# A change to a kernel

A Trainium2 kernel in raw Bass. Each change is traced through the code before it is run; then its result is given, and at the end why.

## The inputs

From the reference program:

~~~python
kernel_name = 'mk_audio_tower_d1_tok_audfeat4096_r4_b67b80'
~~~

The reference program's inputs, by name, type and shape:

~~~text
x: float32 [32, 256, 256]
L0_tok_W_proj: float32 [1024, 1024]
L0_tok_b_proj: float32 [1024]
L0_tok_ln_g: float32 [1024]
L0_tok_ln_b: float32 [1024]
L0_tok_W_wgen: float32 [1024, 40]
L0_tok_b_wgen: float32 [40]
L0_tok_W_ff: float32 [1024, 1024]
L0_tok_b_ff: float32 [1024]
L0_attn_w_qkv: float32 [1536, 1024]
L0_attn_b_qkv: float32 [1536]
L0_attn_w_o: float32 [1024, 512]
L0_attn_b_o: float32 [1024]
L0_ffn_up: float32 [16, 64, 256]
L0_ffn_down: float32 [16, 256, 64]
L0_ffn_perm: int32 [1024]
~~~

## The kernel

This version passes the check below. Parts that the changes do not touch are left out, as marked.

~~~python
import concourse.bass as bass
from concourse import mybir
from contextlib import ExitStack
BATCH, FRAMES, CHANNELS, STRIDE = 32, 256, 256, 4
SEQ = FRAMES // STRIDE
D = CHANNELS * STRIDE
TOKENS = BATCH * SEQ
P = 128
KB = D // P
N = 512
CH = TOKENS // N
TILES = N // P
TAPS, CONV_HEADS = 5, 8
LOGITS = TAPS * CONV_HEADS
# ... lines 15 to 17 left out
FF_HEADS, FF_IN, FF_MID = 16, 64, 256
FFB = 2 * FF_MID // P
# ... lines 20 to 25 left out
UNITS = TILES * CONV_HEADS
def audio_tower(nc, x_t, w_proj, w_ff, w_gen, w_qkv_t, w_o_t, up, down, vecs, perm, *outs):
# ... lines 28 to 33 left out
    stat_s = nc.dram_tensor("stat_s", [2 * CH, 2, N], F32, kind="Internal").ap()
    band_s = nc.dram_tensor("band_s", [UNITS * BAND], F32, kind="Internal").ap()
    ctx = ExitStack()
    with ctx:
        base = (nc.sbuf_base + 63) // 64 * 64
        def place(name, shape, dt, at):
            return nc.alloc_sbuf_tensor_at(name, shape, dt, offset=base + at)
        def sem(name):
            return ctx.enter_context(nc.semaphore(name))
        KIB = 1024
        R1, R2, CONST = 0, 64 * KIB, 128 * KIB
        STAGE = CONST + 7 * KIB
        LNT = STAGE + 8 * KIB
        E = LNT + 10 * KIB
# ... lines 48 to 65 left out
        stage = place("stage", [P, 4, N], F32, STAGE)
# ... lines 67 to 110 left out
        xc_l = place("xc_l", [P, KB, N], F32R, E + 16 * KIB)
        qk = place("qk", [P, 2, N], F32, E + 32 * KIB)
        pr = place("pr", [P, 2, N], F32, E + 40 * KIB)
        pt = place("pt", [P, 2, N], F32, E + 44 * KIB)
        vo = place("vo", [P, N], F32, E + 52 * KIB)
        wo_h = place("wo_h", [P, PAIRS, D], F32R, R2)
        wo_l = place("wo_l", [P, PAIRS, D], F32R, R2 + 16 * KIB)
        vs_h = place("vs_h", [P, PAIRS, N], F32R, R1)
        vs_l = place("vs_l", [P, PAIRS, N], F32R, R1 + 8 * KIB)
        vs = place("vs", [P, PAIRS, N], F32, E + 16 * KIB)
        vs0 = place("vs0", [P, PAIRS, N], F32, LNT)
# ... lines 122 to 129 stand in the diff
        hg = place("hg", [P, 2 * KB, N], F32, R2 + 16 * KIB)
# ... lines 131 to 138 stand in the diff
        masks_ok = sem("masks_ok")
        stage_ld = [sem(f"stage_ld{i}") for i in range(4)]
        w_hi = sem("w_hi")
        w_lo_v = sem("w_lo_v")
        w_lo_g = sem("w_lo_g")
        wg_ok = sem("wg_ok")
        zero_ok, band_zeroed = sem("zero_ok"), sem("band_zeroed")
        a_ld = [sem(f"a_ld{k}") for k in range(KB)]
        a_hi, a_lo, a_used, a_mm, a_ev = (sem(s) for s in ("a_hi", "a_lo", "a_used", "a_mm", "a_ev"))
        a_st = [sem(f"a_st{g}") for g in range(2)]
        ln_pool, ln_mean, ln_d, ln_sq, ln_var, ln_std, ln_rstd = (
            sem(s) for s in ("ln_pool", "ln_mean", "ln_d", "ln_sq", "ln_var", "ln_std", "ln_rstd"))
        st_copied, mean_st, rstd_st = sem("st_copied"), sem("mean_st"), sem("rstd_st")
        b_ld, y_cent = sem("b_ld"), sem("y_cent")
        y_scaled, y_b, yr_hi, yr_lo, yr_used, lg_ev, lgt_mm = (
            sem(s) for s in ("y_scaled", "y_b", "yr_hi", "yr_lo", "yr_used", "lg_ev", "lgt_mm"))
        sm5, exp5, skewed = (sem(s) for s in ("sm5", "exp5", "skewed"))
        band_ld = [sem(f"band_ld{i}") for i in range(2)]
        yt_mm, at_mm, yt_ev, ar_ev = (
            sem(s) for s in ("yt_mm", "at_mm", "yt_ev", "ar_ev"))
        cv_mm, cv_hi, cv_lo, ff_mm, ff_ev, ff_add = (
            sem(s) for s in ("cv_mm", "cv_hi", "cv_lo", "ff_mm", "ff_ev", "ff_add"))
        res_ld = [sem(f"res_ld{i}") for i in range(2)]
        fo_st = [sem(f"fo_st{i}") for i in range(4)]
        c_ld, xc_sc, xc_hi, xc_lo, xc_used = (sem(s) for s in ("c_ld", "xc_sc", "xc_hi", "xc_lo", "xc_used"))
        v_mm, v_ev, qk_mm, q_ev, k_ev = (
            sem(s) for s in ("v_mm", "v_ev", "qk_mm", "q_ev", "k_ev"))
        s_mm, s_masked, s_max, s_sub, s_exp, s_sum, s_rec, s_norm = (
            sem(s) for s in ("s_mm", "s_masked", "s_max", "s_sub", "s_exp", "s_sum", "s_rec", "s_norm"))
        pt_mm, pt0_ev, pt1_ev, pv_mm, vo_ev, vo_st = (
            sem(s) for s in ("pt_mm", "pt0_ev", "pt1_ev", "pv_mm", "vo_ev", "vo_st"))
        vs_ld, vs_hi, vs_lo, vs_used, o_mm, o_ev = (
# ... lines 171 to 180 stand in the diff
                    e.wait_ge(s, c * per + k)
            else:
                e.wait_ge(s, c * per + k)
        def chunks(e, first, last, body):
            body(first)
            if last - first > 1:
                with e.Fori(first + 1, last) as c:
                    body(c)
# ... lines 189 to 193 left out
        def weight_units():
            units = []
# ... lines 196 to 199 left out
            for half in range(2):
                for k in range(KB):
                    cols = slice(half * N, half * N + N)
                    units.append((w_ff[k * P:(k + 1) * P, cols], wf_h[:, k, cols], wf_l[:, k, cols], "g"))
            for k in range(KB):
                units.append((w_qkv_t[k * P:(k + 1) * P, 2 * PART:3 * PART], wv_h[:, k, :], wv_l[:, k, :], "v"))
            for k in range(KB):
                for col, h, l, who in ((0, wq_h, wq_l, "g" if k < 4 else "v"), (1, wk_h, wk_l, "v")):
                    units.append((w_qkv_t[k * P:(k + 1) * P, col * PART:(col + 1) * PART],
                                  h[:, k, :], l[:, k, :], who))
            for half in range(2):
                for k in range(PAIRS):
                    cols = slice(half * N, half * N + N)
# ... lines 213 to 220 stand in the diff
            return units
        units = weight_units()
        U_PROJ, U_FF, U_V, U_QK, U_O, U_DN, U_UP, U_END = 0, 16, 32, 40, 56, 64, 68, 72
        lo_before = [[sum(1 for u in units[:n] if u[3] == who) for n in range(len(units) + 1)] for who in "vg"]
# ... lines 225 to 229 left out
        def unit_load(e, u):
# ... lines 231 to 233 left out
            src = units[u][0]
            if U_DN <= u < U_UP:
                for i in range(4):
                    e.dma_start(stage[:, u % 4, i * P:(i + 1) * P].rearrange("p (b d) -> p b d", b=2),
                                src[:, i]).then_inc(stage_ld[u % 4], 16)
            else:
                dst = stage[:, u % 4, :]
                if u >= U_UP:
                    for i in range(2):
                        for s in range(2):
                            e.dma_start(stage[64 * s:64 * s + 64, u % 4, i * FF_MID:(i + 1) * FF_MID],
                                        up[4 * (u - U_UP) + 2 * i + s]).then_inc(stage_ld[u % 4], 16)
                else:
                    e.dma_start(dst, src).then_inc(stage_ld[u % 4], 16)
        def slot_count(u):
            return sum(16 * (4 if v >= U_DN else 1) for v in range(u % 4, u + 1, 4))
        def unit_views(u):
            st = stage[:, u % 4, :]
            if u < U_DN:
# ... lines 253 to 276 stand in the diff
            pe.matmul(o, wh, xh, start=start, stop=False)
            pe.matmul(o, wh, xl, start=False, stop=False)
            return pe.matmul(o, wl, xh, start=False, stop=stop)
        def ln_sum_pool(g, L, blk):
            g.tensor_tensor(acc[:, :], blk(0), blk(1), ALU.add).then_inc(ln_pool, 1)
            for k in range(2, KB):
                since(g, ln_pool, L, 14, k - 1)
                g.tensor_tensor(acc[:, :], acc[:, :], blk(k), ALU.add).then_inc(ln_pool, 1)
# ... lines 285 to 288 left out
        def ln_center_dve(v, L, k, src, dst):
            if k == 0:
                since(v, ln_mean, L, 1, 1)
            v.tensor_tensor(dst, src, bank[LN_BANK][:, :], ALU.subtract).then_inc(ln_d, 1)
# ... lines 293 to 299 left out
        def ln_var_add(g, L, k):
            since(g, ln_sq, L, 8, k + 1)
            if k > 1:
                since(g, ln_pool, L, 14, 7 + k - 1)
            t = squares(L)
            g.tensor_tensor(vacc[:, :], t[:, 0, :] if k == 1 else vacc[:, :], t[:, k % 2, :],
                            ALU.add).then_inc(ln_pool, 1)
# ... lines 307 to 325 left out
        def stat_copy_act(act, L, S):
            since(act, mean_st, S - 1, 16, 16)
            since(act, ln_d, L - 1, 8, 8)
            since(act, ln_mean, L, 1, 1)
            act.activation(mean_t[:, :], bank[LN_BANK][:, :], ACT.Copy).then_inc(st_copied, 1)
# ... lines 331 to 336 left out
        def stat_square_act(act, L, k):
            since(act, ln_d, L, 8, k + 1)
            act.activation(sq[:, k % 2, :], sq[:, k % 2, :], ACT.Square).then_inc(ln_sq, 1)
        def stat_mean_pe(pe, L):
            since(pe, ln_pool, L, 14, 7)
            pe.matmul(bank[LN_BANK][:, :], mean_w[:, :], acc[:, :], start=True, stop=True).then_inc(ln_mean, 1)
        def stat_var_pe(pe, L, S, b=LN_BANK):
            since(pe, ln_pool, L, 14, 14)
            since(pe, st_copied, S, 1, 1)
            for t in range(TILES):
                tokens = vacc[:, :].rearrange("q (p t) -> q t p", t=TILES)[:, t, :]
                mm = pe.matmul(bank[b][:, t:t + 1], tokens, mean_w[:, 0:1],
                               start=True, stop=True)
            mm.then_inc(ln_var, 1)
        def stat_std_act(act, L, b=LN_BANK):
            since(act, ln_var, L, 1, 1)
            S = L - CH if isinstance(L, int) and L >= 2 * CH else L
            since(act, rstd_st, S - 1, 16, 16)
            act.activation(rstd4[:, :], bank[b][:, 0:TILES], ACT.Sqrt, bias=eps[:, 0:1]).then_inc(ln_std, 1)
        def stat_recip_dve(v, L):
            since(v, ln_std, L, 1, 1)
            v.reciprocal(rstd4[:, :], rstd4[:, :]).then_inc(ln_rstd, 1)
        block = ctx.enter_context(nc.Block())
        @block.sync
        def _(sp):
# ... lines 362 to 388 left out
            def b_load(n):
# ... lines 390 to 399 left out
                dst = db0 if n == 0 else db
# ... lines 401 to 403 left out
            def band_skew(n):
# ... lines 405 to 409 left out
                dst = band_s.rearrange("(u n) -> u n", u=UNITS)[:, 0:P * (P + 1)]
                dst = dst.rearrange("u (t n) -> t u n", t=P)[:, :, 0:TAPS]
                sp.dma_start(dst, wk5[:, :, :]).then_inc(skewed, 16)
            def band_load(n):
# ... lines 414 to 418 left out
                src = band_s.rearrange("(u n) -> u n", u=UNITS)[:, TAPS - 1:TAPS - 1 + P * P]
                src = src.rearrange("u (p n) -> p u n", p=P)
                dst = band0 if n == 0 else band
                for i in range(2):
                    part = slice(i * UNITS // 2, (i + 1) * UNITS // 2)
# ... lines 424 to 506 left out
            for c in range(CH):
# ... lines 508 to 511 left out
                for m in range(PAIRS):
# ... lines 513 to 515 left out
                    if c + 1 == CH and m == 0:
                        for u in range(U_O + 4, U_DN):
                            unit_load(sp, u)
                    if c + 1 == CH and m == 1:
                            h2_load(0)
                            for u in range(U_DN, U_UP):
                                unit_load(sp, u)
            vs_load(1)
            h2_load(1)
            for u in range(U_UP, U_END):
                unit_load(sp, u)
# ... lines 527 to 536 stand in the diff
                if c > 0:
                    stat_store(CH + c - 1, 0)
                for g in range(2):
                    sp.wait_ge(o_ev, 8 * c + 4 * g + 4)
                    sp.dma_start(h2_s[c][g * 4 * P:(g + 1) * 4 * P, :].rearrange("(k p) n -> p k n", p=P),
                                 h2[c % 2][:, 4 * g:4 * g + 4, :]).then_inc(o_st[c % 2][g], 16)
                if c > 0 and c + 1 < CH:
                    h2_load(c + 1)
                if c > 0:
                    stat_store(CH + c - 1, 1)
# ... lines 547 to 557 stand in the diff
                g.memset(t[:, :], value).then_inc(masks_ok, 1)
            g.wait_ge(masks_ok, 7)
            g.affine_select(out=ident[:, :], in_=ident[:, :], compare_op=ALU.not_equal, fill=1.0, base=0,
                            pattern=[[-1, P]], channel_multiplier=1).then_inc(masks_ok, 1)
            for s in range(P // SEQ):
                part = slice(s * SEQ, (s + 1) * SEQ)
                g.wait_ge(masks_ok, 8 + 3 * s)
                g.affine_select(out=valid[part, :], in_=valid[part, :], compare_op=ALU.is_ge, fill=0.0,
                                base=1 - TAPS, pattern=[[1, TAPS]], channel_multiplier=1).then_inc(masks_ok, 1)
                g.wait_ge(masks_ok, 9 + 3 * s)
                g.affine_select(out=maskf[part, part], in_=maskf[part, part], compare_op=ALU.is_gt, fill=0.0,
                                base=0, pattern=[[1, SEQ]], channel_multiplier=-1).then_inc(masks_ok, 1)
                g.wait_ge(masks_ok, 10 + 3 * s)
                g.memset(negs[part, part], MASKED).then_inc(masks_ok, 1)
            g.wait_ge(masks_ok, 14)
            g.tensor_copy(masked[:, :], maskf[:, :]).then_inc(masks_ok, 1)
            for part in range(2):
                g.wait_ge(masks_ok, 15 + part)
                g.affine_select(out=fold[:, :], in_=fold[:, :], compare_op=ALU.not_equal, fill=1.0,
                                base=-part * LOGITS, pattern=[[-1, LOGITS]], channel_multiplier=1).then_inc(masks_ok, 1)
# ... lines 578 to 589 left out
            for k in range(1, KB):
                g.wait_ge(ln_sq, 8 * (CH - 1) + k + 1)
                g.wait_ge(ln_pool, 14 * (CH - 1) + 7 + k - 1)
                g.tensor_tensor(vacc[:, :], d3[:, 0, :] if k == 1 else vacc[:, :], d3[:, k, :],
                                ALU.add).then_inc(ln_pool, 1)
# ... lines 595 to 597 left out
            def b_add(c, m):
                since(g, ff_ev, c, 8, m + 1)
                since(g, res_ld[m % 2], c, 64, 16 * (m // 2 + 1))
                g.tensor_tensor(fo[m % 4][:, :], fo[m % 4][:, :], res[:, m % 2, :], ALU.add).then_inc(ff_add, 1)
# ... lines 602 to 615 left out
            for u in range(U_V, U_O):
                if units[u][3] == "g":
                    unit_lo(g, u)
            with g.Fori(1, CH) as n:
                c_sum(n)
                ln_var_pool(g, n + CH)
                since(g, ln_rstd, n + CH, 1, 1)
                for k in range(KB):
                    g.tensor_tensor(dc[:, k, :], dc[:, k, :], rstd[:, :], ALU.mult).then_inc(xc_sc, 1)
            g.wait_ge(v_mm, 4 * CH)
# ... lines 626 to 634 stand in the diff
                for k in range(1, SUM_SPLIT):
                    g.wait_ge(o_ev, 8 * c + k + 1)
                    stat_sum_pool(g, 2 * CH + c, k, lambda i: h2[c % 2][:, i, :])
            def gather(n, ks=range(KB)):
                for half in range(2):
# ... lines 640 to 688 stand in the diff
            def a_high(c, k):
                since(act, a_ld[k], c, 16, 16)
                released(act, c - 1, k, KB, a_used, a_mm)
                act.activation(xa_h[:, k, :], xs[:, k, :], ACT.Copy).then_inc(a_hi, 1)
# ... lines 693 to 698 left out
            act.activation(wg[:, :, 0, :], wg_raw[:, :, :], ACT.Copy).then_inc(wg_ok, 1)
# ... lines 700 to 724 left out
            def y_base(n, k):
# ... lines 726 to 728 left out
                src, dst = (db0, yb0) if isinstance(n, int) and n == 0 else (db, yb)
                act.activation(dst[:, k, :], src[:, k, :], ACT.Identity,
                               bias=vec[:, LN_B + k:LN_B + k + 1]).then_inc(y_b, 1)
            def y_high(n, k):
                since(act, yr_used, n, 8, k - 1)
                src = db0 if isinstance(n, int) and n == 0 else db
# ... lines 735 to 804 left out
            def b_step(c, ahead):
                first = isinstance(c, int) and c == 0
# ... lines 807 to 868 left out
            def vs_high(c, ks):
                for k in ks:
                    since(act, vs_ld, c, 16, 16)
                    released(act, c - 1, k, PAIRS, vs_used, o_mm)
                    src = vs0 if c == 0 else vs
                    act.activation(vs_h[:, k, :], src[:, k, :], ACT.Copy).then_inc(vs_hi, 1)
# ... lines 875 to 878 left out
            def c_step(c, ahead):
# ... lines 880 to 906 left out
                if not ahead:
                    for u in range(U_O + 4, U_DN):
                        unit_hi(act, u)
                c_pt(c, 2, PT_BANK if ahead else PT_LAST[0])
                c_softmax_exp(c, 3)
                if ahead:
# ... lines 913 to 919 stand in the diff
                if not ahead:
                    c_vals(c, 3)
            chunks(act, 0, CH - 1, lambda c: c_step(c, True))
            c_step(CH - 1, False)
            def xd_high(n, k):
                since(act, xd_sc, n, 8, k + 1)
                since(act, up_mm, n - 1, 32, 4 * k + 4)
                act.activation(xd_h[:, k, :], dd[:, k, :], ACT.Copy).then_inc(xd_hi, 1)
            for c in range(CH):
                if c > 0:
                    L = 2 * CH + c - 1
# ... lines 931 to 937 left out
                else:
                    for half in range(2):
                        act.wait_ge(o_st[0][half], 16 * (CH // 2))
                    xd_high(0, 0)
                    xd_high(0, 1)
                if c > 0:
                    stat_std_act(act, L, VAR_BANK)
                if c + 1 < CH:
                    vs_high(c + 1, [PAIRS - 1])
                if c == 1:
                    for u in range(U_UP, U_END):
# ... lines 949 to 977 stand in the diff
                since(v, a_hi, c, 8, k + 1)
                v.tensor_tensor(xa_l[:, k, :], xs[:, k, :], xa_h[:, k, :].bitcast(F32),
                                ALU.subtract).then_inc(a_lo, 1)
            for k in range(KB):
# ... lines 982 to 986 left out
            v.tensor_tensor(wg[:, :, 1, :], wg_raw[:, :, :], wg[:, :, 0, :].bitcast(F32), ALU.subtract).then_inc(wg_ok, 1)
# ... lines 988 to 997 left out
            def y_center(n, k):
# ... lines 999 to 1001 left out
                v.tensor_tensor(t[:, k, :], t[:, k, :], mt[:, :], ALU.subtract).then_inc(y_cent, 1)
            def y_scale(n, k):
                since(v, y_cent, n, 8, k + 1)
                t = db0 if isinstance(n, int) and n == 0 else db
                v.scalar_tensor_tensor(out=t[:, k, :], in0=t[:, k, :], scalar=vec[:, LN_G + k:LN_G + k + 1],
                                       in1=rt[:, :], op0=ALU.mult, op1=ALU.mult).then_inc(y_scaled, 1)
# ... lines 1008 to 1012 left out
            def y_low(n, k):
                since(v, y_b, n, 8, k + 1)
                since(v, yr_hi, n, 8, k + 1)
                src = yb0 if isinstance(n, int) and n == 0 else yb
                v.tensor_tensor(yr_l[:, k % 2, :], src[:, k, :], yr_h[:, k % 2, :].bitcast(F32),
                                ALU.subtract).then_inc(yr_lo, 1)
            def gates(n):
                since(v, lgt_mm, n, 1, 1)
                since(v, skewed, n - 1, 16, 16)
                per = [P, UNITS, TAPS]
# ... lines 1023 to 1106 left out
            def c_softmax_in(c, m):
                for j in range(2):
                    i = 2 * m + j + 1
                    S = bank[4 + j]
# ... lines 1111 to 1148 left out
            def o_low(c, ks):
                for k in ks:
                    since(v, vs_hi, c, 4, k + 1)
                    src = vs0 if c == 0 else vs
# ... lines 1153 to 1185 left out
            def o_evac(c, ms):
                for m in ms:
                    v.wait_ge(o_ld[c % 2][m // 4], 16 * (c // 2 + 1))
                    v.wait_ge(o_mm, 8 * c + m + 1)
                    v.scalar_tensor_tensor(out=h2[c % 2][:, m, :], in0=bank[m][:, :],
                                           scalar=vec[:, B_O + m:B_O + m + 1], in1=h2[c % 2][:, m, :],
                                           op0=ALU.add, op1=ALU.add).then_inc(o_ev, 1)
            def o_sum(c):
                for m in range(SUM_SPLIT, KB):
                    v.wait_ge(o_ev, 8 * c + m + 1)
                    v.wait_ge(ln_pool, 14 * (2 * CH + c) + m - 1)
                    v.tensor_tensor(acc[:, :], acc[:, :], h2[c % 2][:, m, :], ALU.add).then_inc(ln_pool, 1)
            def o_center(c, ks):
                for k in ks:
# ... lines 1200 to 1226 stand in the diff
                if c > 0:
                    o_center(c - 1, range(4))
                o_evac(c, A_GROUPS[0])
                for k in range(4, KB) if c > 0 else ():
                    o_center(c - 1, [k])
                    if c == CH - 1:
                        d_prep(0, [k - 4])
# ... lines 1234 to 1236 left out
                if c == CH - 1:
                    xd_low(0, 0)
                    xd_low(0, 1)
                o_evac(c, A_GROUPS[2])
                if c + 1 < CH:
                    o_low(c + 1, [PAIRS - 1])
                o_sum(c)
# ... lines 1244 to 1284 stand in the diff
            def a_group(c, g, k):
                ms = A_GROUPS[g]
                if k == 0:
                    since(pe, a_ev, c - 1, 8, ms[-1] + 1)
                    if g == 2 and isinstance(c, int) and c == CH - 1:
                        pe.wait_ge(st_copied, c)
                    elif g == 2:
# ... lines 1292 to 1296 left out
                for m in ms:
                    cols = slice(m * P, (m + 1) * P)
                    mm = split3(pe, bank[m][:, :], (wp_h[:, k, cols], wp_l[:, k, cols]),
                                (xa_h[:, k, :], xa_l[:, k, :]), k == 0, k == KB - 1)
                    if k == KB - 1:
                        mm.then_inc(a_mm, 1)
                if g == 2 and k < KB - 1:
                    mm.then_inc(a_used, 1)
# ... lines 1305 to 1320 left out
            def gate_block(n, k):
# ... lines 1322 to 1327 left out
                for whole in (True, False) if k == 0 else (False, True):
                    if whole:
                        mm = pe.matmul(bank[7][0:2 * LOGITS, :], wg[:, k, :, :], yr_h[:, k % 2, :],
                                       start=k == 0, stop=k == KB - 1)
                    else:
                        mm = pe.matmul(bank[7][0:LOGITS, :], wg[:, k, 0, :], yr_l[:, k % 2, :],
                                       start=False, stop=False)
                mm.then_inc(yr_used, 1)
            def gate_turn(n):
                for t in range(TILES):
                    mm = pe.matmul(bank[gate_turn_bank(n)][:, t * LOGITS:(t + 1) * LOGITS],
                                   lg[:, t * P:(t + 1) * P], fold[0:2 * LOGITS, :], start=True, stop=True)
                mm.then_inc(lgt_mm, 1)
            def turn(n, h):
                first = isinstance(n, int) and n == 0
# ... lines 1343 to 1353 left out
                for t in range(TILES):
                    mm = pe.transpose(bank[YT_BANK + h % 2][:, t * P:(t + 1) * P], y[:, h, t * P:(t + 1) * P],
# ... lines 1356 to 1361 left out
                for t in range(TILES):
                    mm = pe.transpose(bank[AT_BANK + h % 2][:, t * P:(t + 1) * P], b[:, h * TILES + t, :],
                                      ident[:, :])
                mm.then_inc(at_mm, 1)
            def conv(n, h):
# ... lines 1367 to 1372 left out
                for t in range(TILES):
                    cols = slice(t * P, (t + 1) * P)
                    mm = pe.matmul(bank[CV_BANK + h % 2][:, cols], yt[:, h % 2, cols], ar[:, h % 2, cols],
                                   start=True, stop=True)
                mm.then_inc(cv_mm, 1)
            def ff_group(c, g, k):
# ... lines 1379 to 1383 left out
                for m in ms:
                    cols = slice(m * P, (m + 1) * P)
                    mm = split3(pe, bank[m][:, :], (wf_h[:, k, cols], wf_l[:, k, cols]),
# ... lines 1387 to 1389 left out
            def b_step(c, ahead):
                first = isinstance(c, int) and c == 0
# ... lines 1392 to 1450 left out
            def c_values(c, ts, beside=None):
# ... lines 1452 to 1459 left out
                for k in range(KB):
# ... lines 1461 to 1465 left out
                    for t in ts:
                        cols = slice(t * P, (t + 1) * P)
                        mm = split3(pe, bank[t][:, :], (xc_h[:, k, cols], xc_l[:, k, cols]),
# ... lines 1469 to 1471 left out
            def c_qk(c, m, beside=None):
                first = isinstance(c, int) and c == 0
# ... lines 1474 to 1479 left out
                for k in range(KB):
# ... lines 1481 to 1484 left out
                    for i, (wh, wl) in enumerate(((wq_h, wq_l), (wk_h, wk_l))):
                        mm = split3(pe, bank[i][:, :], (wh[:, k, cols], wl[:, k, cols]),
# ... lines 1487 to 1493 left out
            def c_scores(c, m):
# ... lines 1495 to 1498 left out
                for t in range(TILES):
                    cols = slice(t * P, (t + 1) * P)
                    for j, r in enumerate(heads):
                        mm = pe.matmul(bank[4 + j][:, cols], qk[r, 0, cols], qk[r, 1, cols], start=True, stop=True)
                        if t == TILES - 1:
                            mm.then_inc(s_mm, 1)
            def c_turn(c, m, banks=PT_BANK):
                for j in range(2):
# ... lines 1507 to 1510 left out
                    for t in range(TILES):
                        cols = slice(t * P, (t + 1) * P)
                        mm = pe.transpose(bank[banks[j]][:, cols], pr[:, j, cols], ident[:, :])
                    mm.then_inc(pt_mm, 1)
            def c_mix(c, m, js=(0, 1)):
                for j in js:
# ... lines 1517 to 1519 left out
                    for t in range(TILES):
                        cols = slice(t * P, (t + 1) * P)
                        mm = pe.matmul(bank[7][:, cols], vv[:, t, m * P:(m + 1) * P], pt[:, j, cols],
# ... lines 1523 to 1555 left out
            def o_group(c, g, k):
# ... lines 1557 to 1567 left out
                for m in ms:
                    cols = slice(m * P, (m + 1) * P)
                    mm = split3(pe, bank[m][:, :], (wo_h[:, k, cols], wo_l[:, k, cols]),
# ... lines 1571 to 1573 left out
                if g == 2 and k < PAIRS - 1:
                    mm.then_inc(vs_used, 1)
# ... lines 1576 to 1602 left out
            def ff_up(c, a, blk):
                if blk == 0:
                    since(pe, xd_lo, c, 8, a + 1)
                since(pe, gelu_ok, c, 32, 4 * a + 2 * blk - 2)
                cols = slice(blk * P, (blk + 1) * P)
                halves = [slice(FF_IN * j, FF_IN * (j + 1)) for j in range(2)]
                passes = ((up_h, xd_h), (up_h, xd_l), (up_l, xd_h))
                for n, (w, x) in enumerate(passes):
                    for j, r in enumerate(halves):
                        mm = pe.matmul(bank[2 * blk + j][:, :], w[r, a, cols], x[r, a, :],
# ... lines 1613 to 1638 stand in the diff
                if blk == VAR_BANK // 2:
# ... lines 1640 to 1647 stand in the diff
TURN_AFTER = [6, 8]
# ... lines 1649 to 1658 stand in the diff
    return 0 if isinstance(n, int) and n == 0 else 7
def kernel(**inputs):
    import numpy as np
    import concourse.bacc as bacc
# ... lines 1663 to 1682 left out
    for name, v in arrays.items():
        v = np.ascontiguousarray(v)
        given[name] = v
        args.append(nc.dram_tensor(name, v.shape, mybir.dt.from_np(v.dtype), kind="ExternalInput").ap())
    for c in range(CH):
        args.append(nc.dram_tensor(f"out_{c}", (D, N), mybir.dt.float32, kind="ExternalOutput").ap())
# ... lines 1689 to 1692 left out
~~~

## The check

Each version is built for the chip and then run in the instruction-level simulator with its race detector on. The run must end, and the outputs must be finite and agree with the reference within bounds. A version can fail by a data race, a semaphore race, a deadlock, NaN or inf, wrong values, a read of memory that it has not written, or a refusal by the build. The simulator fills memory that was never written with NaN and refuses most reads of bytes that still belong to an earlier tile.

## Change 1, to the kernel above

~~~diff
--- before.py
+++ after.py
@@ -122,8 +122,10 @@
         h2 = [place(f"h2_{i}", [P, KB, N], F32, E + 32 * i * KIB) for i in range(2)]
         up_h = place("up_h", [P, KB, FF_MID], F32R, R1 + 16 * KIB)
         up_l = place("up_l", [P, KB, FF_MID], F32R, R1 + 24 * KIB)
-        dn_h = place("dn_h", [P, KB * FFB, P], F32R, R1 + 32 * KIB)
-        dn_l = place("dn_l", [P, KB * FFB, P], F32R, R1 + 48 * KIB)
+        at = R1 + 32 * KIB
+        dn_h = place("dn_h", [P, KB * 2 * len(SPLIT), P], F32R, at) if SPLIT else None
+        dn_l = place("dn_l", [P, KB * 2 * len(SPLIT), P], F32R, at + 8 * KIB * len(SPLIT)) if SPLIT else None
+        dn_f = place("dn_f", [P, KB * 2 * len(PLAIN), P], F32, at + 16 * KIB * len(SPLIT)) if PLAIN else None
         gt = place("gt", [P, FFB, N], F32, R2)
         g_h = place("g_h", [P, FFB, N], F32R, R2 + 8 * KIB)
         g_l = place("g_l", [P, FFB, N], F32R, R1)
@@ -131,8 +133,8 @@
         dd = place("dd", [P, KB, N], F32, R2 + 48 * KIB)
         xd_h = place("xd_h", [P, KB, N], F32R, E)
         xd_l = place("xd_l", [P, KB, N], F32R, E + 16 * KIB)
-        mtd = place("mtd", [P, N], F32, E + 48 * KIB)
-        rtd = place("rtd", [P, N], F32, E + 50 * KIB)
+        mtd = [place(f"mtd{i}", [P, N], F32, at) for i, at in enumerate((E + 48 * KIB, R1 + 8 * KIB))]
+        rtd = [place(f"rtd{i}", [P, N], F32, at) for i, at in enumerate((E + 50 * KIB, R1 + 10 * KIB))]
         bank = [ctx.enter_context(nc.psum_tensor(f"bank{i}", [P, N], F32)) for i in range(8)]
         LN_BANK = 6
         const_ld = sem("const_ld")
@@ -171,10 +173,12 @@
             sem(s) for s in ("vs_ld", "vs_hi", "vs_lo", "vs_used", "o_mm", "o_ev"))
         o_ld = [[sem(f"o_ld{i}{g}") for g in range(2)] for i in range(2)]
         o_st = [[sem(f"o_st{i}{g}") for g in range(2)] for i in range(2)]
-        d_ld, d_cent = sem("d_ld"), sem("d_cent")
-        g_ld, xd_sc, xd_hi, xd_lo = (sem(s) for s in ("g_ld", "xd_sc", "xd_hi", "xd_lo"))
-        up_mm, gelu_ok, g_hi, g_lo, g_used, d_ev, d_st, dn_zero = (
-            sem(s) for s in ("up_mm", "gelu_ok", "g_hi", "g_lo", "g_used", "d_ev", "d_st", "dn_zero"))
+        d_ld, d_cent = [sem(f"d_ld{i}") for i in range(2)], sem("d_cent")
+        xd_sc, xd_hi, xd_lo = (sem(s) for s in ("xd_sc", "xd_hi", "xd_lo"))
+        g_ld = [[sem(f"g_ld{i}{k}") for k in range(KB)] for i in range(2)]
+        d_st = [sem(f"d_st{k}") for k in range(KB)]
+        up_mm, gelu_ok, g_hi, g_lo, g_used, d_ev, dn_zero = (
+            sem(s) for s in ("up_mm", "gelu_ok", "g_hi", "g_lo", "g_used", "d_ev", "dn_zero"))
         def since(e, s, c, per, k):
             if isinstance(c, int):
                 if c * per + k > 0:
@@ -213,8 +217,7 @@
                     units.append((w_o_t[k * P:(k + 1) * P, cols], wo_h[:, k, cols], wo_l[:, k, cols], "g"))
             for head in range(0, FF_HEADS, 4):
                 src = down[head:head + 4].rearrange("h (b p) d -> p h b d", p=P)
-                sl = slice(2 * head, 2 * head + 8)
-                units.append((src, dn_h[:, sl, :], dn_l[:, sl, :], "g"))
+                units.append((src, None, None, "g"))
             for k in range(0, KB, 2):
                 src = up[2 * k:2 * k + 4].rearrange("(a s) d m -> (s d) a m", s=2)
                 units.append((src, up_h[:, k:k + 2, :], up_l[:, k:k + 2, :], "g"))
@@ -253,24 +256,28 @@
                 return [(st, units[u][1], units[u][2])]
             if u >= U_UP:
                 return [(st.rearrange("p (a m) -> p a m", a=2), units[u][1], units[u][2])]
-            v4 = st.rearrange("p (a s b d) -> p a s b d", a=2, s=2, b=2)
-            out_views = []
-            for s in range(2):
-                h, l = (t.rearrange("p (a s b) (c d) -> p a s b c d", a=2, s=2, c=2)[:, :, s, :, s, :]
-                        for t in (units[u][1], units[u][2]))
-                out_views.append((v4[:, :, s], h, l))
-            return out_views
+            return [(dn_stage(u, s), dn_part(dn_h, SPLIT, u, s), dn_part(dn_l, SPLIT, u, s)) for s in SPLIT]
+        def dn_stage(u, s):
+            return stage[:, u % 4, :].rearrange("p (a s b d) -> p a s b d", a=2, s=2, b=2)[:, :, s]
+        def dn_part(t, kinds, u, s):
+            per = 4 * len(kinds)
+            part = t[:, per * (u - U_DN):per * (u - U_DN + 1), :]
+            return part.rearrange("p (a s b) (c d) -> p a s b c d", a=2, b=2, c=2)[:, :, kinds.index(s), :, s, :]
         def unit_hi(act, u):
             act.wait_ge(stage_ld[u % 4], slot_count(u))
-            for i, (st, h, _) in enumerate(unit_views(u)):
+            for st, h, _ in unit_views(u):
                 ins = act.activation(h, st, ACT.Copy)
+            if U_DN <= u < U_UP and not SPLIT:
+                ins = act.activation(dn_part(dn_f, PLAIN, u, 0), dn_stage(u, 0), ACT.Copy)
             ins.then_inc(w_hi, 1)
         def unit_lo(e, u):
             e.wait_ge(w_hi, u + 1)
             e.wait_ge(stage_ld[u % 4], slot_count(u))
             s = w_lo_v if units[u][3] == "v" else w_lo_g
-            for i, (st, h, l) in enumerate(unit_views(u)):
+            for st, h, l in unit_views(u):
                 ins = e.tensor_tensor(l, st, h.bitcast(F32), ALU.subtract)
+            if U_DN <= u < U_UP and 1 in PLAIN:
+                ins = e.tensor_copy(dn_part(dn_f, PLAIN, u, 1), dn_stage(u, 1))
             ins.then_inc(s, 1)
         def split3(pe, o, w_hl, x_hl, start, stop):
             (wh, wl), (xh, xl) = w_hl, x_hl
@@ -527,10 +534,12 @@
             def d_stat_load(n):
                 sp.wait_ge(mean_st, 16 * (CH + n + 1))
                 sp.wait_ge(rstd_st, 16 * (CH + n + 1))
-                if n > 0:
-                    sp.wait_ge(xd_sc, 8 * n)
-                sp.dma_start(mtd[:, :], stat_s[CH + n, 0].partition_broadcast(P)).then_inc(d_ld, 16)
-                sp.dma_start(rtd[:, :], stat_s[CH + n, 1].partition_broadcast(P)).then_inc(d_ld, 16)
+                if n == 1:
+                    sp.wait_ge(o_mm, 8 * CH)
+                if n >= 2:
+                    sp.wait_ge(xd_sc, 8 * (n - 1))
+                sp.dma_start(mtd[n % 2][:, :], stat_s[CH + n, 0].partition_broadcast(P)).then_inc(d_ld[n % 2], 16)
+                sp.dma_start(rtd[n % 2][:, :], stat_s[CH + n, 1].partition_broadcast(P)).then_inc(d_ld[n % 2], 16)
             for c in range(CH):
                 if 1 <= c < CH - 1:
                     vs_load(c + 1)
@@ -547,11 +556,12 @@
                 if c == 1:
                     d_stat_load(0)
             d_stat_load(1)
+            d_stat_load(2)
             stat_store(2 * CH - 1, 0)
             stat_store(2 * CH - 1, 1)
-            for n in range(2, CH):
-                d_stat_load(n)
-            sp.wait_ge(d_st, 16 * KB * CH)
+            d_stat_load(3)
+            for k in range(KB):
+                sp.wait_ge(d_st[k], 16 * CH)
         @block.gpsimd
         def _(g):
             for t, value in ((ident, 0.0), (mean_w, 1.0 / D), (eps, EPS), (valid, 1.0), (maskf, 1.0), (negs, OTHER), (fold, 0.0)):
@@ -626,9 +636,9 @@
             for u in range(U_O, U_DN):
                 unit_lo(g, u)
             g.wait_ge(qk_mm, 8 * CH)
-            g.memset(dn_h[:, :, :].bitcast(F32), 0.0).then_inc(dn_zero, 1)
-            g.memset(dn_l[:, :, :].bitcast(F32), 0.0).then_inc(dn_zero, 1)
-            g.wait_ge(dn_zero, 2)
+            for part in [x[:, :, :].bitcast(F32) for x in (dn_h, dn_l) if SPLIT] + [dn_f[:, :, :] for _ in PLAIN[:1]]:
+                g.memset(part, 0.0).then_inc(dn_zero, 1)
+            g.wait_ge(dn_zero, DN_PARTS)
             for u in range(U_DN, U_UP):
                 unit_lo(g, u)
             def o_sum(c):
@@ -640,49 +650,41 @@
                     g.wait_ge(o_st[n % 2][half], 16 * (n // 2 + 1))
                 if n == 1:
                     g.wait_ge(o_mm, 8 * CH)
-                    g.wait_ge(g_ld, 16 * KB)
-                if n >= 2:
-                    g.wait_ge(d_st, 16 * KB * (n - 1))
                 for k in ks:
+                    if n >= 2:
+                        g.wait_ge(d_st[k], 16 * (n - 1))
                     g.indirect_dma_start(out=hg[:, hg_block(n) + k, :], out_offset=None, in_=h2_s[n],
                                          in_offset=bass.IndirectOffsetOnAxis(ap=rows[:, k:k + 1], axis=0))\
-                     .then_inc(g_ld, 16)
+                     .then_inc(g_ld[n % 2][k], 16)
             def scatter(c, k):
                 g.wait_ge(d_ev, 8 * c + k + 1)
                 g.indirect_dma_start(out=outs[c],
                                      out_offset=bass.IndirectOffsetOnAxis(ap=rows[:, k:k + 1], axis=0),
-                                     in_=hg[:, hg_block(c) + k, :], in_offset=None).then_inc(d_st, 16)
+                                     in_=hg[:, hg_block(c) + k, :], in_offset=None).then_inc(d_st[k], 16)
             g.wait_ge(const_ld, 32)
             o_sum(0)
             for c in range(1, CH):
                 if c == 2:
                     gather(0, range(4))
                 if c == 3:
-                    g.wait_ge(g_ld, 64)
                     gather(0, range(4, KB))
                 ln_var_pool(g, 2 * CH + c - 1)
                 o_sum(c)
                 if c == 1:
                     for u in range(U_UP, U_END):
                         unit_lo(g, u)
-            def d_scale(n, k):
-                g.wait_ge(d_cent, 8 * n + k + 1)
-                g.tensor_tensor(dd[:, k, :], dd[:, k, :], rtd[:, :], ALU.mult).then_inc(xd_sc, 1)
             gather(1)
-            for c in range(CH):
-                if c > 0 and c + 1 < CH:
-                    gather(c + 1)
-                for a in range(KB + 1):
-                    if c == 0:
-                        for k in STAT_AT.get(a, ()):
-                            if k > 0:
-                                ln_var_add(g, 3 * CH - 1, k)
-                    if c + 1 < CH:
-                        for k in XD_PREP.get(a, ()):
-                            d_scale(c + 1, k)
-                    if a > 0:
-                        scatter(c, a - 1)
-            g.wait_ge(d_st, 16 * KB * CH)
+            for s in range(CH * KB + 1):
+                k = s - STAT_FROM
+                if 0 < k < KB:
+                    ln_var_add(g, 3 * CH - 1, k)
+                if s > 0:
+                    scatter((s - 1) // KB, (s - 1) % KB)
+                n, k = divmod(s - GATHER_AFTER, KB)
+                if 0 <= n < CH - 2:
+                    gather(n + 2, [k])
+            for k in range(KB):
+                g.wait_ge(d_st[k], 16 * CH)
         @block.scalar
         def _(act):
             act.dma_start(wg_raw[:, :, :], w_gen.rearrange("(k p) n -> p k n", p=P)).then_inc(wg_ok, 16)
@@ -913,7 +915,7 @@
                     c_qk(c + 1, 0)
                 c_vals(c, 2)
                 if not ahead:
-                    act.wait_ge(dn_zero, 2)
+                    act.wait_ge(dn_zero, DN_PARTS)
                     for u in range(U_DN, U_UP):
                         unit_hi(act, u)
                 c_pt(c, 3, PT_BANK if ahead else PT_LAST[1])
@@ -949,29 +951,32 @@
                         unit_hi(act, u)
             def gelus(c, a):
                 for i in range(FFB):
-                    since(act, up_mm, c, 32, 4 * a + i + 1)
-                    since(act, g_lo, c, 32, 4 * a + i - 3)
+                    act.wait_ge(up_mm, 32 * c + 4 * a + i + 1)
+                    if 4 * (8 * c + a) >= 4:
+                        if i % 2 in SPLIT:
+                            act.wait_ge(g_lo, halves_done(8 * c + a - 1, i))
+                        else:
+                            act.wait_ge(g_used, 4 * (8 * c + a - 1) + i + 1)
                     act.activation(gt[:, i, :], bank[i][:, :], ACT.Gelu).then_inc(gelu_ok, 1)
-                    since(act, gelu_ok, c, 32, 4 * a + i + 1)
-                    since(act, g_used, c, 32, 4 * a + i - 3)
-                    act.activation(g_h[:, i, :], gt[:, i, :], ACT.Copy).then_inc(g_hi, 1)
-            def d_step(c, ahead):
-                first = isinstance(c, int) and c == 0
-                for a in range(KB):
-                    gelus(c, a)
-                    if first:
-                        if a == 2:
-                            stat_copy_act(act, 3 * CH - 1, 2 * CH - 1)
-                        for k in STAT_AT.get(a - 1, ()):
-                            stat_square_act(act, 3 * CH - 1, k)
-                        for k in XD_FIRST.get(a, ()):
-                            xd_high(0, k)
-                if first:
-                    for k in STAT_AT[KB - 1]:
-                        stat_square_act(act, 3 * CH - 1, k)
-                    stat_std_act(act, 3 * CH - 1)
-            chunks(act, 0, CH - 1, lambda c: d_step(c, True))
-            d_step(CH - 1, False)
+                    if i % 2 in SPLIT:
+                        act.wait_ge(gelu_ok, 32 * c + 4 * a + i + 1)
+                        if 8 * c + a > 0:
+                            act.wait_ge(g_used, 4 * (8 * c + a - 1) + i + 1)
+                        act.activation(g_h[:, i, :], gt[:, i, :], ACT.Copy).then_inc(g_hi, 1)
+            L = 3 * CH - 1
+            for s in range(CH * KB):
+                gelus(s // KB, s % KB)
+                for k in XD_FIRST.get(s, ()):
+                    xd_high(0, k)
+                n, k = divmod(s - PREP_AFTER, KB)
+                if 0 <= n < CH - 1:
+                    xd_high(n + 1, k)
+                if s == 2:
+                    stat_copy_act(act, L, 2 * CH - 1)
+                if 0 <= s - STAT_FROM < KB:
+                    stat_square_act(act, L, s - STAT_FROM)
+                if s == STAT_FROM + KB:
+                    stat_std_act(act, L)
         @block.vector
         def _(v):
             def a_low(c, k):
@@ -1200,27 +1205,22 @@
                     stat_center(v, 2 * CH + c, CH + c, k, h2[c % 2][:, k, :])
             def d_prep(n, ks):
                 for k in ks:
-                    if k == 0 and isinstance(n, int) and n == 0:
-                        v.wait_ge(g_ld, 64)
-                        v.wait_ge(d_ld, 32)
-                    elif k == 0:
-                        since(v, g_ld, n, 16 * KB, 16 * KB)
-                        since(v, d_ld, n, 32, 32)
-                    elif k == 4 and isinstance(n, int) and n == 0:
-                        v.wait_ge(g_ld, 128)
-                    since(v, xd_lo, n - 1, 8, k + 1)
-                    since(v, xd_hi, n - 1, 8, k + 1)
-                    if isinstance(n, int):
-                        dst, src, mean = dd[:, k, :], hg[:, hg_block(n) + k, :], mtd[:, :]
-                    else:
-                        dst, src, mean = dd[:, k:k + 1, :], hg[:, bass.ds(hg_block(n) + k, 1), :], mtd[:, :].unsqueeze(1)
-                    v.tensor_tensor(dst, src, mean, ALU.subtract).then_inc(d_cent, 1)
-                for k in ks if isinstance(n, int) and n == 0 else ():
-                    v.wait_ge(d_cent, k + 1)
-                    v.tensor_tensor(dd[:, k, :], dd[:, k, :], rtd[:, :], ALU.mult).then_inc(xd_sc, 1)
+                    v.wait_ge(g_ld[n % 2][k], 16 * (n // 2 + 1))
+                    v.wait_ge(d_ld[n % 2], 32 * (n // 2 + 1))
+                    if n > 0:
+                        v.wait_ge(xd_lo, 8 * (n - 1) + k + 1)
+                        v.wait_ge(xd_hi, 8 * (n - 1) + k + 1)
+                    v.tensor_tensor(dd[:, k, :], hg[:, hg_block(n) + k, :], mtd[n % 2][:, :],
+                                    ALU.subtract).then_inc(d_cent, 1)
+                for k in ks:
+                    d_scale(n, k)
+            def d_scale(n, k):
+                v.wait_ge(d_cent, 8 * n + k + 1)
+                v.tensor_tensor(dd[:, k, :], dd[:, k, :], rtd[n % 2][:, :], ALU.mult).then_inc(xd_sc, 1)
             def xd_low(n, k):
                 since(v, xd_sc, n, 8, k + 1)
                 since(v, xd_hi, n, 8, k + 1)
+                since(v, up_mm, n - 1, 32, 4 * k + 4)
                 v.tensor_tensor(xd_l[:, k, :], dd[:, k, :], xd_h[:, k, :].bitcast(F32),
                                 ALU.subtract).then_inc(xd_lo, 1)
             for c in range(CH):
@@ -1244,41 +1244,38 @@
                 if 0 < c < CH - 1:
                     stat_recip_dve(v, 2 * CH + c - 1)
             def d_add(c, a):
-                since(v, g_used, c, 32, 4 * a + 4)
-                if isinstance(c, int):
-                    dst, src = hg[:, hg_block(c) + a, :], bank[4 + a % 2][:, :]
-                else:
-                    dst, src = hg[:, bass.ds(hg_block(c) + a, 1), :], bank[4 + a % 2][:, :].unsqueeze(1)
-                v.tensor_tensor(dst, src, dst, ALU.add).then_inc(d_ev, 1)
-            def d_step(c, ahead):
-                first = isinstance(c, int) and c == 0
-                for a in range(KB):
-                    for i in range(FFB):
-                        since(v, g_hi, c, 32, 4 * a + i + 1)
-                        v.tensor_tensor(g_l[:, i, :], gt[:, i, :], g_h[:, i, :].bitcast(F32),
-                                        ALU.subtract).then_inc(g_lo, 1)
-                    if a >= 1:
-                        d_add(c, a - 1)
-                    elif not first:
-                        d_add(c - 1, KB - 1)
-                    if first:
-                        o_center(CH - 1, STAT_AT.get(a, ()))
-                        for k in XD_FIRST.get(a, ()):
-                            xd_low(0, k)
-                        d_prep(0, [k + 2 for k in XD_FIRST.get(a, ()) if k + 2 < KB])
-                        if a == 0:
-                            stat_recip_dve(v, 3 * CH - 2)
-                    if ahead:
-                        d_prep(c + 1, XD_PREP.get(a, ()))
-                        for k in XD_SPLIT.get(a, ()):
-                            since(v, xd_sc, c + 1, 8, k + 1)
-                            since(v, up_mm, c, 32, 4 * k + 4)
-                            v.tensor_copy(xd_h[:, k, :], dd[:, k, :]).then_inc(xd_hi, 1)
-                            xd_low(c + 1, k)
-                if first:
+                v.wait_ge(g_used, 32 * c + 4 * a + 4)
+                dst = hg[:, hg_block(c) + a, :]
+                v.tensor_tensor(dst, bank[4 + a % 2][:, :], dst, ALU.add).then_inc(d_ev, 1)
+            def g_low(c, a, i):
+                v.wait_ge(g_hi, halves_done(8 * c + a, i))
+                if 8 * c + a > 0:
+                    v.wait_ge(g_used, 4 * (8 * c + a - 1) + i + 1)
+                v.tensor_tensor(g_l[:, i, :], gt[:, i, :], g_h[:, i, :].bitcast(F32), ALU.subtract).then_inc(g_lo, 1)
+            for s in range(CH * KB):
+                c, a = divmod(s, KB)
+                parts = [i for i in range(FFB) if i % 2 in SPLIT]
+                for i in parts[:len(parts) // 2]:
+                    g_low(c, a, i)
+                if s > 0:
+                    d_add((s - 1) // KB, (s - 1) % KB)
+                n, k = divmod(s - PREP_AFTER, KB)
+                if 0 <= n < CH - 1:
+                    d_prep(n + 1, [k])
+                for i in parts[len(parts) // 2:]:
+                    g_low(c, a, i)
+                n, k = divmod(s - PREP_AFTER - 1, KB)
+                if 0 <= n < CH - 1:
+                    xd_low(n + 1, k)
+                for k in XD_FIRST.get(s, ()):
+                    xd_low(0, k)
+                d_prep(0, [k + 2 for k in XD_FIRST.get(s, ()) if k + 2 < KB])
+                if s == 0:
+                    stat_recip_dve(v, 3 * CH - 2)
+                if 0 <= s - STAT_FROM < KB:
+                    o_center(CH - 1, [s - STAT_FROM])
+                if s == STAT_FROM + KB:
                     stat_recip_dve(v, 3 * CH - 1)
-            chunks(v, 0, CH - 1, lambda c: d_step(c, True))
-            d_step(CH - 1, False)
             d_add(CH - 1, KB - 1)
         @block.tensor
         def _(pe):
@@ -1613,26 +1610,20 @@
                                        start=n == 0, stop=n == len(passes) - 1)
                 mm.then_inc(up_mm, 2)
             def ff_down(c, a, i):
-                since(pe, g_lo, c, 32, 4 * a + i + 1)
-                if i == 0:
-                    since(pe, d_ev, c, 8, a - 1)
-                n = FFB * a + 2 * (i % 2) + i // 2
-                mm = split3(pe, bank[4 + a % 2][:, :], (dn_h[:, n, :], dn_l[:, n, :]),
-                            (g_h[:, i, :], g_l[:, i, :]), i == 0, i == FFB - 1)
+                head, blk = i % 2, i // 2
+                if i == 0 and 8 * c + a > 1:
+                    pe.wait_ge(d_ev, 8 * c + a - 1)
+                o = bank[4 + a % 2][:, :]
+                if head in SPLIT:
+                    pe.wait_ge(g_lo, halves_done(8 * c + a, i))
+                    n = 2 * len(SPLIT) * a + 2 * SPLIT.index(head) + blk
+                    mm = split3(pe, o, (dn_h[:, n, :], dn_l[:, n, :]), (g_h[:, i, :], g_l[:, i, :]),
+                                i == 0, i == FFB - 1)
+                else:
+                    pe.wait_ge(gelu_ok, 32 * c + 4 * a + i + 1)
+                    n = 2 * len(PLAIN) * a + 2 * PLAIN.index(head) + blk
+                    mm = pe.matmul(o, dn_f[:, n, :], gt[:, i, :], start=i == 0, stop=i == FFB - 1)
                 mm.then_inc(g_used, 1)
-            def d_step(c, ahead):
-                for a in range(KB):
-                    for blk in range(2):
-                        if a + 1 < KB:
-                            ff_up(c, a + 1, blk)
-                        elif ahead:
-                            ff_up(c + 1, 0, blk)
-                        ff_down(c, a, 2 * blk)
-                        ff_down(c, a, 2 * blk + 1)
-                    if isinstance(c, int) and c == 0 and a == 1:
-                        stat_mean_pe(pe, 3 * CH - 1)
-                if isinstance(c, int) and c == 0:
-                    stat_var_pe(pe, 3 * CH - 1, 2 * CH - 1)
             pe.wait_ge(o_ev, 8 * (CH - 1) + 4)
             wait_units(pe, U_END)
             for blk in range(2):
@@ -1640,8 +1631,17 @@
                     pe.wait_ge(ln_std, 3 * CH - 1)
                 ff_up(0, 0, blk)
             pe.wait_ge(o_ev, 8 * CH)
-            chunks(pe, 0, CH - 1, lambda c: d_step(c, True))
-            d_step(CH - 1, False)
+            for s in range(CH * KB):
+                c, a = divmod(s, KB)
+                for blk in range(2):
+                    if s + 1 < CH * KB:
+                        ff_up((s + 1) // KB, (s + 1) % KB, blk)
+                    ff_down(c, a, 2 * blk)
+                    ff_down(c, a, 2 * blk + 1)
+                if s == 1:
+                    stat_mean_pe(pe, 3 * CH - 1)
+                if s == STAT_FROM + KB - 1:
+                    stat_var_pe(pe, 3 * CH - 1, 2 * CH - 1)
 A_GROUPS = [(0, 1, 2), (3, 4, 5), (6, 7)]
 YT_BANK, AT_BANK, CV_BANK = 0, 2, 4
 GATES_AT = [{0: (0,), 1: (1, 2), 2: (3, 4), 3: (5, 6), 4: (7,)}, {4: (0, 1), 5: (2, 3), 6: (4, 5), 7: (6, 7)}]
@@ -1649,10 +1649,12 @@
 PT_BANK, PT_LAST = (2, 3), ((6, 3), (6, 7))
 SUM_SPLIT = 5
 VAR_BANK = 3
-XD_PREP = {3: (0, 1), 4: (2, 3), 5: (4, 5), 6: (6, 7)}
 XD_FIRST = {0: (2, 3), 1: (4, 5), 2: (6, 7)}
-STAT_AT = {2: (0, 1), 4: (2, 3), 5: (4,), 6: (5,), 7: (6, 7)}
-XD_SPLIT = {4: (0, 1), 5: (2, 3), 6: (4, 5), 7: (6, 7)}
+SPLIT, PLAIN = (), (0, 1)
+DN_PARTS = 2 * (len(SPLIT) > 0) + (len(PLAIN) > 0)
+PREP_AFTER, STAT_FROM, GATHER_AFTER = 3, 5, 4
+def halves_done(s, i):
+    return 2 * len(SPLIT) * s + len(SPLIT) * (i // 2) + SPLIT.index(i % 2) + 1
 def hg_block(n):
     return (n + 1) % 2 * KB
 def gate_turn_bank(n):
~~~

### Trace

**Step 1. The hunks in order.**
- Layout: `dn_h`/`dn_l` become conditional, and `dn_f` (F32) is new at R1+32K. `mtd`/`rtd` become pairs, the second at R1+8K and R1+10K.
- Semaphores: `d_ld` x2, `g_ld` 2x8, `d_st` x8.
- Weight units: units 64..67 carry `None` views; `dn_stage` and `dn_part` are new; `unit_hi`/`unit_lo` get PLAIN branches.
- SP: `d_stat_load` waits and order, final waits.
- Pool: zeroing, gather/scatter semaphores, one flat loop of 32 steps, `d_scale` gone.
- - ACT: `dn_zero` wait, `gelus`, flat loop with the other `xd_high` calls, all but `xd_high(0, 0)` and `xd_high(0, 1)`.
- DVE: `d_prep` with scale, `xd_low` wait, flat loop.
- PE: `ff_down` plain path, flat loop.
- Constants: `SPLIT, PLAIN = (), (0, 1)`, `DN_PARTS` = 1, `PREP_AFTER, STAT_FROM, GATHER_AFTER = 3, 5, 4`.

**Step 2. Space and aliases.** CH = 4, KB = 8, FFB = 4. `dn_f` is 8·4 blocks of 128 fp32, 16 KiB, so R1+32K..48K, inside the old `dn_h`. The new `mtd[1]`, `rtd[1]` take R1+8K..12K. `g_l` ends at R1+8K and `up_h` starts at R1+16K. `vs_l` lies there, and its last reader is the o projection. `d_stat_load(1)` has `sp.wait_ge(o_mm, 8 * CH)`, the full count of 32. That line closes the alias.

**Step 3. Empty SPLIT in Python.** Is `ins` unbound or `None` sliced? For u = 64, `unit_views` returns an empty list. `unit_hi` then takes `not SPLIT` and sets `ins`; `unit_lo` takes `1 in PLAIN` and sets `ins`. The memset list never evaluates `x[:, :, :]` with SPLIT empty, leaving one memset; both waits use `DN_PARTS` = 1. `halves_done` is reached only behind `in SPLIT` or from the empty `parts`. Nothing breaks.

**Step 4. Down weights.** `dn_part`: per = 8, slice 8(u-64)..+8, split to a=2, s=2, b=2 and c=2, d=64; after indexing [P,2,2,64]. `dn_stage` gives [P,2,2,64] from 512 columns. Block index is 8(u-64)+4a+2s+b, columns 64s..64s+63. `ff_down` reads `n = 4a + 2*head + blk` with head = i%2, blk = i//2, while `ff_up` fills bank 2·blk+j. They agree: pair 3, i = 2 gives n = 13, head 0, block 1. The unused 64 columns come from the zeroing. ACT writes s = 0 after `dn_zero`; Pool writes s = 1 after `dn_zero` and `w_hi`, on disjoint bytes. The body of `wait_units` is left out; each `w_lo_g` increment still follows `w_hi` u+1.

**Step 5. Operand legality.** `pe.matmul(o, dn_f, gt)` has F32 on both sides, K = 128, M = 128, N = 512: one bank. The attention scores already multiply F32 tiles this way. Pool's `tensor_copy` is SBUF to SBUF. Products of unsplit fp32 carry no coarser rounding than the three passes.

**Step 6. gt, banks 0..3.** Can ACT overwrite `gt[i]` before PE has read it? At s it waits `g_used` 4(s-1)+i+1; PE increments in order i = 0..3, so s = 1, i = 0 needs 1 and s = 31, i = 3 needs 124. PE waits `gelu_ok` 4s+i+1. `ff_up` at a+1 waits for the gelus of the same two banks. At s = 0 `gt` lies over `wo_h`; `up_mm` comes after the o matmuls in PE order, and the Trainium skill's TensorE page says matmuls complete in program order.

**Step 7. Banks 4, 5.** At s = 0 and 1, `pe.wait_ge(o_ev, 8 * CH)` covers the old readers. From s = 2 PE waits `d_ev` s-1, which is `d_add(s-2)`, same parity since KB is even. `d_add(s)` waits `g_used` 4s+4, so DVE reads one bank while PE may write only the other. No collision.

**Step 8. xd pipeline.** First chunk: k 0..3 prepared earlier; DVE s = 0 does low 2,3 and prep 4,5; s = 1 low 4,5 and prep 6,7; s = 2 low 6,7. PE at s = 1 needs k = 2, ready in DVE s = 0 without any `d_add`. Next chunks: prep (n+1,k) at 3+8n+k, ACT high in the same step, low one step later. PE's `ff_up` for that k is at step 7+8n+k. Overwrites: `xd_high` and the new line in `xd_low` both wait `up_mm` 32n+4k+4; `d_prep` waits `xd_lo` and `xd_hi` of the preceding chunk. `d_scale` waits `d_cent`, needed here since the automatic DRAIN after each DVE op does not order a read after a write.

**Step 9. Does SP deadlock?** `d_stat_load(2)` waits `xd_sc` 8, reached in DVE s = 1, and the count-7 statistics. The reciprocal for L = 10 ends DVE s = 0, which depends on ACT's `gelus(0)`, PE's first up and `ln_std` 11, all earlier ACT work. Then `stat_store(7, ...)`: copy at ACT s = 2, reciprocal at s = 13. `d_stat_load(3)` needs `xd_sc` 16 (DVE s = 10) and both counts 128. DVE first wants `d_ld[1]` 64 at s = 19. Reuse of `mtd[0]` after 8 scales and `mtd[1]` after 16 is complete. Each `d_ld` wait is for both DMAs in full.

**Step 10. Late statistics.** Center k and square k at s = 5+k; Pool adds k = 1..7 at s = 6..12 before its scatter; PE's variance at the end of s = 12; sqrt and reciprocal at 13. DVE center 2 at s = 7 would need Pool's add 1 at s = 6, which needs squares 0 and 1 of steps 5 and 6. No cycle. `stat_center`'s body is left out; its place after `stat_copy_act` cannot be checked there.

**Step 11. Gather and scatter.** Scatter (0,k) is issued at Pool s = k+1 and gather (2,k) at 4+k waits `d_st[k]` 16; scatter (1,k) comes at 9+k, so nobody else can supply that 16. Gather (3,k) at 12+k waits 32, before scatter (2,k) at 17+k. Blocks: 0 and 2 in 8..15, 1 and 3 in 0..7. DVE reads chunk 2 at 11+k on `g_ld[0][k]` 32, chunk 3 at 19+k on 32. Removed `g_ld` waits are replaced by per-k semaphores with one DMA outstanding. Gather 1 keeps the `o_mm` wait for `wo_l`. At the end scatters (2,k) and (3,k) may overlap, but write different outputs and are awaited by the full 64.

**Step 12. Semaphore supply.** Adding the printed declarations gives about 142, against 256 in the skill overview.

**Step 13. Weighing.** No printed line yields a fault. The riskiest new access is the DMA into `mtd[1]`/`rtd[1]` over `vs_l`, closed by `sp.wait_ge(o_mm, 8 * CH)`; next the one-pass read of `gt`, closed by the `g_used` wait in `gelus`. The residue is unseen waits in `stat_center` and `wait_units`. The forecast is a pass.

Verdict before the run: it passes the check (chance of passing: 86 in 100).

### Result

The version passed the check. It also gave the right result on a Trainium2 chip.

## Why change 1 passed

A near version failed with a semaphore race:

~~~text
SemaphoreRace: DVE (I-5089) waits for semaphore $215 g_ld4 >= 16, which can be met by Pool (I-1410) (incremented it to 16) and also by Pool (I-1468) (incremented it to 32): on hardware the wait may pass after either.
~~~

From that version to this one:

~~~diff
--- before.py
+++ after.py
@@ -176,5 +176,6 @@
         d_ld, d_cent = [sem(f"d_ld{i}") for i in range(2)], sem("d_cent")
         xd_sc, xd_hi, xd_lo = (sem(s) for s in ("xd_sc", "xd_hi", "xd_lo"))
-        g_ld, d_st = [sem(f"g_ld{k}") for k in range(KB)], [sem(f"d_st{k}") for k in range(KB)]
+        g_ld = [[sem(f"g_ld{i}{k}") for k in range(KB)] for i in range(2)]
+        d_st = [sem(f"d_st{k}") for k in range(KB)]
         up_mm, gelu_ok, g_hi, g_lo, g_used, d_ev, dn_zero = (
             sem(s) for s in ("up_mm", "gelu_ok", "g_hi", "g_lo", "g_used", "d_ev", "dn_zero"))
@@ -655,5 +656,5 @@
                     g.indirect_dma_start(out=hg[:, hg_block(n) + k, :], out_offset=None, in_=h2_s[n],
                                          in_offset=bass.IndirectOffsetOnAxis(ap=rows[:, k:k + 1], axis=0))\
-                     .then_inc(g_ld[k], 16)
+                     .then_inc(g_ld[n % 2][k], 16)
             def scatter(c, k):
                 g.wait_ge(d_ev, 8 * c + k + 1)
@@ -1205,5 +1206,5 @@
             def d_prep(n, ks):
                 for k in ks:
-                    v.wait_ge(g_ld[k], 16 * (n + 1))
+                    v.wait_ge(g_ld[n % 2][k], 16 * (n // 2 + 1))
                     v.wait_ge(d_ld[n % 2], 32 * (n // 2 + 1))
                     if n > 0:
~~~

The place most easily broken is the gather count, because Pool issues `gather(1)` after `gather(0, range(4, KB))` with no wait for the earlier data. In the near version both increment `g_ld[k]`, and DVE's chunk-0 wait is `16 * (n + 1)` = 16. The message names `g_ld4 >= 16` with Pool increments to 16 and to 32. Likely I-1410 is gather (0,4) and I-1468 is gather (1,4).

The message's rule is that a wait must not be one that a later, unordered increment can also meet. The Trainium skill's DMA page gives the chip side: two DMAs in flight on one semaphore can fill a count before the first has landed.

Here `.then_inc(g_ld[n % 2][k], 16)` splits them, and DVE waits `16 * (n // 2 + 1)`. Gathers 0 and 2 still share `g_ld[0][k]`, but gather (2,k) first waits `d_st[k]` at 16. Scatter (0,k) supplies that after `d_ev`, and DVE reaches that `d_add` only past its own 16-wait. Gather (3,k) is held likewise by `d_st[k]` at 32, which needs scatter (1,k).

The trace in hindsight. The forecast was right. Step 11 decided it: it recounted the gather and scatter steps and found "per-k semaphores with one DMA outstanding". It did not say that the parity index carries this for gathers 0 and 1, nor link DVE's 16-wait to `d_ev`; the near run shows per-k alone fails. A number in step 1 is wrong: it gives Pool's flat loop 32 steps, but `for s in range(CH * KB + 1)` makes 33, the last one issuing scatter (3,7). Nothing in the verdict rests on it. Step 5's rounding remark was a guess, and steps 4 and 10 rested on the left-out bodies of `wait_units` and `stat_center`. The pass in simulator and on chip settles these doubts for this version.

To carry over. When a change removes completion waits between DMAs issued ahead, check for each semaphore that the next DMA incrementing it is issued only after the previous one has completed or the consumer has passed its wait for it, unless the wait is for the full count of all of them; a semaphore per block index is not enough if two chunks' DMAs can be in flight and a wait counts only one of them.
